# A change to a kernel

A Trainium2 kernel in raw Bass. Each change is traced through the code before it is run; then its result is given, and at the end why.

## The inputs

From the reference program:

~~~python
kernel_name = 'mk_seq_postln_d1_jaxref_r4_9fe9e4'
~~~

The reference program's inputs, by name, type and shape:

~~~text
L0_attn_X: float32 [8, 512, 256]
L0_attn_Wq: float32 [512, 256]
L0_attn_Wk: float32 [512, 256]
L0_attn_Wv: float32 [512, 256]
L0_attn_Wo: float32 [256, 512]
L0_attn_lq1: float32 [16, 16]
L0_attn_lk1: float32 [16, 16]
L0_attn_lq2: float32 [16, 16]
L0_attn_lk2: float32 [16, 16]
L0_attn_rms_scale: float32 [32]
L0_ffn_norm_gamma: float32 [256]
L0_ffn_slot_norm_gamma: float32 [256]
L0_ffn_slot_embeds: float32 [8, 128, 256]
L0_ffn_w1: float32 [8, 256, 1024]
L0_ffn_b1: float32 [8, 1024]
L0_ffn_w2: float32 [8, 1024, 256]
L0_ffn_b2: float32 [8, 256]
~~~

## The kernel

This version passes the check below. Parts that the changes do not touch are left out, as marked.

~~~python
import numpy as np
import concourse.bass as bass
from concourse import mybir
from contextlib import ExitStack
F32 = mybir.dt.float32
F32R = mybir.dt.float32r
ALU = mybir.AluOpType
ACT = mybir.ActivationFunctionType
AX = mybir.AxisListType
DBG = None
NB, N, D = 8, 512, 256
H, DH, DV = 16, 16, 32
E, S, HID = 8, 128, 1024
M = E * S
HD = H * DV
P = 128
NT, DC, HG = N // P, D // P, HD // P
STEPS = 2 * HG
HC = HID // P
LAMBDA_INIT = 0.8
EPS = 1e-5
NEG = -1e30
S_START = 3
START = 1
PARTS = ((0, 0), (0, 1), (1, 0))
STEP_ORDER = "aBBBBaapaaBBBBTapBBaSapapaapppp"
LAST_ORDER = "ppppppppXBqBBqBBBBqBBBppppppppqSqqmqmmqmmvwwnvfffnfvxxfnf22vfr2rD1frD2frD2cfrDsf12rDftc2rDfs12rDffDfscf1fsffcffff"
QK_ORDER = [k for hg in range(HG) for k in (hg, HG + hg)]
# ... lines 29 to 34 left out
def phase1_schedules():
# ... lines 36 to 39 left out
    def values(s):
        return [(kind, s, j) for kind in ("PVS", "PVV") for j in range(NT)] if s >= 0 else []
# ... lines 42 to 46 left out
    for s in range(STEPS - 1):
        turn += woven(STEP_ORDER, {
            "p": values(s - 1), "B": exponentials(s), "a": score(s + 2) if s + 2 < STEPS else [],
            "T": [("T", s + 1, 0)], "S": [("SQ", s // 2 - 1, 0)] if s and s % 2 == 0 else []})
    last = STEPS - 1
    turn += woven(LAST_ORDER, {
        "p": values(last - 1) + values(last), "B": exponentials(last), "S": [("SQ", HG - 1, 0)],
        "X": x_split, "t": [("T", 0, 0)], "q": projections, "v": v_units, "f": score(0) + score(1),
        "m": units("MS", 1) + units("MB", HG), "n": units("LN", 3), "w": units("WO", 2),
        "x": units("XNT", DC), "2": units("L2", E), "r": units("DN", E), "1": units("L1", NT),
        "c": units("CN", NT), "D": units("TD", E),
        "s": [("SL", a, b) for a in range(2) for b in range(DC)]})
# ... lines 59 to 66 left out
U_UNITS = [x for x in TURN if x[0] == "SL" or (x[0] in ("PVS", "PVV") and x[2] == NT - 1)]
# ... lines 68 to 88 left out
def layer(nc, t, out, stop_after=3):
    ctx = ExitStack()
    with ctx:
# ... lines 92 to 104 left out
        mask_a = keep("mask_a", [P, N])
# ... lines 106 to 108 left out
        w_qk = [keep(f"w_qk{hl}", [P, 2, DC, HD], F32R) for hl in range(2)]
        w_v = [keep(f"w_v{hl}", [P, DC, HD], F32R) for hl in range(2)]
        w_o = [keep(f"w_o{hl}", [P, HG, D], F32R) for hl in range(2)]
        sn_t = [keep(f"sn_t{hl}", [P, DC, M], F32R) for hl in range(2)]
        gamma = keep("gamma", [P, D])
        q_stack = keep("q_stack", [P, H, N], F32R)
        k_stack = keep("k_stack", [P, H, N], F32R)
        v_sb = keep("v_sb", [P, NT, HD])
        xn_t = [keep(f"xn_t{hl}", [P, DC, N], F32R) for hl in range(2)]
        x_raw = keep("x_raw", [P, DC, N])
        x_res = keep("x_res", [P, NT, D])
# ... lines 120 to 123 left out
        small = keep("small", [P, 80])
# ... lines 125 to 128 left out
        x_t, stage, on, disp, e_c, xn = [], [], [], [], [], []
        for hl in range(2):
            tensor, at = place(f"x_t{hl}", [P, DC, N], F32R, at)
            x_t.append(tensor)
        for k in range(3):
            tensor, at = place(f"stage{k}", [P, 2, N], F32R, at)
            stage.append(tensor)
        for hl in range(2):
            tensor, at = place(f"on{hl}", [P, HG, N], F32R, at)
# ... lines 138 to 140 left out
        for hl in range(2):
            tensor, at = place(f"disp{hl}", [P, NT, M], F32R, at)
            disp.append(tensor)
        for k in range(2):
            tensor, at = place(f"e_c{k}", [P, M], F32, at)
            e_c.append(tensor)
        assert at <= top[0]
        r_at = top[0]
        o_sb, a2 = place("o_sb", [P, HG, N], F32, r_at)
        o_tmp, a2 = place("o_tmp", [P, 2, N], F32, a2)
        o_sq, a2 = place("o_sq", [P, HG, N], F32, a2)
        xn_f, a3 = place("xn_f", [P, NT, D], F32, r_at)
        slots = nc.alloc_sbuf_tensor_at("slots", [P, DC, 512], F32, offset=r_at)
        for hl in range(2):
            tensor, a3 = place(f"xn{hl}", [P, NT, D], F32R, a3)
            xn.append(tensor)
        ed_t, a3 = place("ed_t", [P, 4, N], F32, a3)
        assert max(a2, a3) <= nc.sbuf_usable_end, (max(a2, a3), nc.sbuf_usable_end)
        raw_at = p_at
        w_qk_raw, raw_at = place("w_qk_raw", [P, 2, DC, HD], F32, raw_at)
        w_v_raw, raw_at = place("w_v_raw", [P, DC, HD], F32, raw_at)
        w_o_raw, raw_at = place("w_o_raw", [P, HG, D], F32, raw_at)
        slot_raw, raw_at = place("slot_raw", [P, E, D], F32, raw_at)
        slot_n, raw_at = place("slot_n", [P, E, D], F32, raw_at)
        slot_gamma, raw_at = place("slot_gamma", [P, D], F32, raw_at)
        rms_col, raw_at = place("rms_col", [P, 1], F32, raw_at)
        lam_in, raw_at = place("lam_in", [P, 4, HG, DH], F32, raw_at)
        lam_sum, raw_at = place("lam_sum", [P, 2, HG], F32, raw_at)
        assert raw_at <= nc.sbuf_usable_end
        psum = ctx.enter_context(nc.psum_tensor("psum", [P, 8, 512], F32))
        qk_scr = nc.dram_tensor("qk_scr", [2, 2, HD, N], F32, **({"kind": DBG} if DBG else {})).ap()
        x_scr = nc.dram_tensor("x_scr", [NB, P, NT, D], F32, **({"kind": DBG} if DBG else {})).ap()
        ec_scr = nc.dram_tensor("ec_scr", [NB, NT, P, M], F32, **({"kind": DBG} if DBG else {})).ap()
        sl_scr = nc.dram_tensor("sl_scr", [E, DC, P, NB, S], F32, **({"kind": DBG} if DBG else {})).ap()
        eo_scr = nc.dram_tensor("eo_scr", [NB, S, E, D], F32, **({"kind": DBG} if DBG else {})).ap()
        start_scr = nc.dram_tensor("start_scr", [2, 16, 16], F32).ap()
        def lo_part(eng, lo, src, hi):
            return eng.tensor_tensor(lo, src, hi.bitcast(F32), ALU.subtract)
        slot_in, const_in, pro_dve, pro_pool, pro_const, pro_act, pro_pe = (
            sem(x) for x in ("slot_in", "const_in", "pro_dve", "pro_pool", "pro_const", "pro_act", "pro_pe"))
        slot_loads = [(slot_raw, t["slot"]), (slot_gamma, t["slot_gamma"]), (ident, t["ident"])]
        const_loads = [(w_qk_raw, t["w_qk"]), (w_v_raw, t["w_v"]), (lam_in, t["lam_in"]),
                       (w_o_raw, t["w_o"]), (rms_col, t["rms_col"]), (mask_a, t["mask_a"]),
                       (head_mean, t["head_mean"]), (head_rows, t["head_rows"]), (gamma, t["gamma"])]
        SN_UNITS = [(c, g) for c in range(DC) for g in range(2)]
        def sn_bank(n):
            return psum[:, n, :]
        squares_ready, slot_ready, dots_ready = 1, 4, 6
        with nc.Block() as block:
            @block.sync
            def _(sp):
                for dst, src in slot_loads:
# ... lines 193 to 199 left out
            def _(dve):
                v = nc.vector
                n = [0]
                def link(ins):
                    n[0] += 1
                    ins.then_inc(pro_dve, 1)
                    dve.wait_ge(pro_dve, n[0])
                v.memset(ones[:], 1.0)
                dve.wait_ge(slot_in, 16 * len(slot_loads))
                for e in range(E):
                    ins = v.tensor_tensor_reduce(
                        out=slot_n[:, e], in0=slot_raw[:, e], in1=slot_raw[:, e], scale=1.0, scalar=0.0,
                        op0=ALU.mult, op1=ALU.add, accum_out=small[:, e:e + 1])
                link(ins)
                assert n[0] == squares_ready
                dve.wait_ge(pro_pool, 1)
                link(v.tensor_scalar(small[:, 8:16], small[:, 8:16], 1e-12, float(D) ** -0.5,
                                     ALU.max, ALU.mult))
                link(v.reciprocal(small[:, 16:24], small[:, 8:16]))
                for e in range(E):
                    ins = v.scalar_tensor_tensor(slot_n[:, e], slot_raw[:, e], small[:, 16 + e:17 + e],
                                                 slot_gamma[:], ALU.mult, ALU.mult)
                link(ins)
                assert n[0] == slot_ready
                dve.wait_ge(const_in, 16 * len(const_loads))
                link(v.tensor_tensor(lam_in[:, 0:2], lam_in[:, 0:2], lam_in[:, 2:4], ALU.mult))
                link(v.reduce_sum(lam_sum[:], lam_in[:, 0:2], AX.X))
                assert n[0] == dots_ready
                v.tensor_copy(w_qk[0][:], w_qk_raw[:])
                link(v.tensor_copy(w_v[0][:], w_v_raw[:]))
                lo_part(v, w_qk[1][:], w_qk_raw[:], w_qk[0][:])
                lo_part(v, w_v[1][:], w_v_raw[:], w_v[0][:])
                link(v.tensor_scalar(w_o_raw[:], w_o_raw[:], rms_col[:, 0:1], 1.0 - LAMBDA_INIT,
                                     ALU.mult, ALU.mult))
                link(v.tensor_copy(w_o[0][:], w_o_raw[:]))
# ... lines 235 to 240 left out
                link(v.tensor_tensor(neg_lam[:], lam_sum[:, 1, :], lam_sum[:, 0, :], ALU.subtract))
                link(v.tensor_scalar(neg_lam[:], neg_lam[:], -LAMBDA_INIT, None, ALU.add))
            @block.gpsimd
            def _(pool):
# ... lines 245 to 247 left out
                g.memset(small[:, 40:48], 0.5).then_inc(pro_const, 1)
                pool.wait_ge(pro_const, 1)
                pool.wait_ge(pro_dve, squares_ready)
                g.tensor_tensor(small[:, 8:16], small[:, 0:8], small[:, 40:48], ALU.pow)\
# ... lines 252 to 255 left out
            def _(act):
                for k, (c, g) in enumerate(SN_UNITS):
                    act.wait_ge(pro_pe, k + 1)
                    nc.scalar.activation(sn_t[0][:, c, 512 * g:512 * g + 512], sn_bank(k), ACT.Copy)\
                        .then_inc(pro_act, 1)
                act.wait_ge(pro_dve, dots_ready)
                nc.scalar.activation(lam_sum[:], lam_sum[:], ACT.Exp).then_inc(pro_act, 1)
            @block.tensor
            def _(pe):
                pe.wait_ge(pro_dve, slot_ready)
                for k, (c, g) in enumerate(SN_UNITS):
                    for e in range(4):
                        last = nc.tensor.transpose(sn_bank(k)[:, P * e:P * e + P],
                                                   slot_n[:, 4 * g + e, P * c:P * c + P], ident[:])
                    last.then_inc(pro_pe, 1)
        (w_ready, w_dve, w_act, s_ready, s_done, u_ready, u_dve, u_act, xt_in, xt_split, qk_hi, stack_first, stack_rest,
         xres_in, masked, o_ready, squares, o_squared, r_ready, on_ready, stats_ready, rstd_ready, x_ready,
         sq_ready, norm_ready, xn_ready, xnt_hi, gneg_ready, ed_ready, td_hi, cneg_ready,
         ec_ready, x_out, chain_d, chain_p) = (sem(x) for x in (
             "w_ready w_dve w_act s_ready s_done u_ready u_dve u_act xt_in xt_split qk_hi stack_first stack_rest "
             "xres_in masked o_ready squares o_squared r_ready on_ready stats_ready rstd_ready x_ready "
             "sq_ready norm_ready xn_ready xnt_hi gneg_ready ed_ready td_hi cneg_ready "
             "ec_ready x_out chain_d chain_p").split())
        stage_out = [sem(f"stage_out{k}") for k in range(3)]
        m_row_in = [sem(f"m_row_in{k}") for k in range(2)]
        slots_out = [sem(f"slots_out{k}") for k in range(DC)]
        ec_out = [sem(f"ec_out{k}") for k in range(2)]
        STAGE_USES = [len(range(k, 8, 3)) for k in range(3)]
        stacks = (q_stack, k_stack)
        STACK_PARTS = ((0, 0, 1), (0, 1, 0))
        def last_turn(i):
            return isinstance(i, int) and i == NB - 1
        def ahead(i):
            return isinstance(i, int) and i < 0
        def w_units(i):
            return W_FIRST if ahead(i) else W_LAST if last_turn(i) else W_UNITS
        def w_seq(i, kind, a, b=0):
            return w_units(i).index((kind, a, b))
        def s_seq(kind, a, b=0):
            return S_UNITS.index((kind, a, b))
        def u_seq(kind, a, b=NT - 1):
            return U_UNITS.index((kind, a, b))
# ... lines 298 to 327 left out
        def u_by_dve(i, n):
            return u_dve, i * U_DVE + read_by(U_UNITS, u_reader, "dve", n) + START
        def u_by_act(i, n):
            return u_act, i * U_ACT + read_by(U_UNITS, u_reader, "act", n) + START
        def u_free(i, n):
            by = u_by_dve if u_reader(U_UNITS[n - 2]) == "dve" else u_by_act
# ... lines 334 to 338 left out
        r_rms = o_tmp[:, 0, :]
        with nc.Block() as block:
            @block.tensor
            def _(pe):
# ... lines 343 to 347 left out
                def turn(i, schedule):
                    for kind, a, b in schedule:
                        if kind == "QK":
                            qk, hg = a // HG, a % HG
# ... lines 352 to 356 left out
                            products(w_unit(i, n), [
                                (w_qk[x][:, qk, c, P * hg:P * hg + P], x_t[y][:, c, :])
                                for c in range(DC) for x, y in PARTS]).then_inc(w_ready, 1)
                        elif kind == "VP":
# ... lines 361 to 363 left out
                            products(w_unit(i, n), [
                                (x_t[x][:, c, P * a:P * a + P], w_v[y][:, c, :])
                                for c in range(DC) for x, y in PARTS]).then_inc(w_ready, 1)
                        elif kind == "A":
# ... lines 368 to 374 left out
                            r, hg = 64 * (a % 2), a // 2
                            for h, qt, col in A_PIECES[b]:
                                keys = P * (qt + 1)
                                last = mm(w_unit(i, n)[:, col:col + keys],
                                          q_stack[r:r + 49, 4 * hg + h, P * qt:P * qt + P],
                                          k_stack[r:r + 49, 4 * hg + h, 0:keys], start=True, stop=True)
# ... lines 381 to 388 left out
                        elif kind == "B":
# ... lines 390 to 393 left out
                            r, hg = 64 * (a % 2), a // 2
                            for h, j, col in b_pieces(b):
                                q0 = P * j
                                last = mm(s_bank(n)[:, col:col + N - q0],
                                          k_stack[r:r + 50, 4 * hg + h, q0:q0 + P],
                                          q_stack[r:r + 50, 4 * hg + h, q0:N], start=True, stop=True)
                            last.then_inc(s_ready, 1)
                        elif kind in ("PVS", "PVV"):
                            n = u_seq(kind, a, NT - 1)
# ... lines 403 to 405 left out
                            hg = a // 2
                            for h in range(4):
                                unit, col = p_piece(h, b)
                                q0 = P * b
                                stationary = (ones[:] if kind == "PVS" else
                                              v_sb[:, b, DV * (4 * hg + h):DV * (4 * hg + h) + DV])
                                last = mm(u_bank(n)[DV * h:DV * h + DV, q0:N], stationary,
                                          p_sb[a % 2][:, unit, col:col + N - q0],
# ... lines 414 to 416 left out
                        elif kind == "MS":
# ... lines 418 to 420 left out
                            for hg in range(HG):
                                last = mm(w_unit(i, n)[DV * hg:DV * hg + DV, :], head_mean[:],
                                          o_sq[:, hg, :], start=True, stop=True, skip_group_check=True)
# ... lines 424 to 431 left out
                        elif kind == "WO":
# ... lines 433 to 437 left out
                            for k in range(2):
                                qt = 2 * a + k
                                last = products(w_unit(i, n)[:, D * k:D * k + D], [
                                    (on[x][:, hg, P * qt:P * qt + P], w_o[y][:, hg, :])
                                    for hg in range(HG) for x, y in PARTS])
                            last.then_inc(w_ready, 1)
                        elif kind == "XNT":
# ... lines 445 to 447 left out
                            pe.wait_ge(xn_ready, 2 * i + 1)
# ... lines 449 to 452 left out
                        elif kind == "L2":
# ... lines 454 to 457 left out
                            products(s_bank(n), [
                                (sn_t[x][:, c, P * a:P * a + P], xn_t[y][:, c, :])
                                for c in range(DC) for x, y in PARTS]).then_inc(s_ready, 1)
                        elif kind == "L1":
                            for k in range(2):
                                n = s_seq(kind, a, k)
                                pe.wait_ge(*s_free(i, n))
                                products(s_bank(n), [
                                    (xn_t[x][:, c, P * a:P * a + P], sn_t[y][:, c, 512 * k:512 * k + 512])
                                    for c in range(DC) for x, y in PARTS]).then_inc(s_ready, 1)
                        elif kind == "TD":
# ... lines 469 to 471 left out
                            pe.wait_ge(ed_ready, i * E + a + 1)
                            for k in range(NT):
                                last = nc.tensor.transpose(w_unit(i, n)[:, P * k:P * k + P],
                                                           ed_t[:, a % 4, P * k:P * k + P], ident[:])
                            last.then_inc(w_ready, 1)
                        elif kind == "SL":
                            n = u_seq(kind, a, b)
# ... lines 479 to 481 left out
                            if (a, b) == (0, 0):
                                pe.wait_ge(xn_ready, 2 * i + 2)
# ... lines 484 to 487 left out
                with pe.Fori(0, NB - 1) as i:
                    turn(i, TURN)
                turn(NB - 1, LAST)
            @block.sync
            def _(sp):
                def turn(i, schedule):
                    for kind, a, b in schedule:
# ... lines 495 to 504 left out
                        elif kind == "QK":
                            sp.wait_ge(*w_by_dve(i, w_seq(i, kind, a) + 1))
                            qk, hg, pos = a // HG, a % HG, QK_ORDER.index(a)
                            sp.dma_start(qk_scr[qk, :, P * hg:P * hg + P, :].rearrange("l p n -> p l n"),
                                         stage[pos % 3][:].bitcast(F32)).then_inc(stage_out[pos % 3], 16)
                            if pos in (1, 7):
# ... lines 511 to 518 left out
                                for q in range(2):
                                    view = qk_scr[q].rearrange("l (h m r) n -> l m r h n", m=2, r=DH)
# ... lines 521 to 533 left out
                        elif kind == "XNT" and a == 0:
                            sp.wait_ge(x_ready, i + 1)
                            sp.nop(nofuse=True)
                            sp.dma_start(x_scr[bass.ds(i, 1)].rearrange("o p k d -> p (o k) d"), x_res[:])\
                                .then_inc(x_out, 16)
                        elif kind == "SL":
                            sp.wait_ge(*u_by_act(i, u_seq(kind, a, b) + 1))
                            sp.nop(nofuse=True)
                            sp.dma_start(
                                sl_scr[4 * a:4 * a + 4, b, :, bass.ds(i, 1), :]
                                .rearrange("e p o s -> p (e o) s"),
                                slots[:, b, :].rearrange("p (e s) -> p e s", e=4)).then_inc(slots_out[b], 16)
                        elif kind == "CN":
                            sp.wait_ge(ec_ready, i * NT + a + 1)
                            sp.nop(nofuse=True)
                            sp.dma_start(ec_scr[bass.ds(i, 1), a].rearrange("o p m -> (o p) m"),
                                         e_c[a % 2][:]).then_inc(ec_out[a % 2], 16)
                    if ahead(i):
                        return
                    sp.wait_ge(xn_ready, 2 * i + 2)
                    sp.nop(nofuse=True)
                    for c in range(DC):
# ... lines 556 to 563 left out
                with sp.Fori(0, NB - 1) as i:
                    turn(i, TURN)
                turn(NB - 1, LAST)
            @block.scalar
            def _(act):
                ac = nc.scalar.activation
                def turn(i, schedule):
                    for kind, a, b in schedule:
                        if kind in W_READER:
                            n = w_seq(i, kind, a, b)
                        if kind == "QK":
# ... lines 575 to 579 left out
                            ac(stage[pos % 3][:, 0, :], w_unit(i, n), ACT.Copy).then_inc(qk_hi, 1)
                        elif kind == "VP":
                            act.wait_ge(*w_made(i, n))
                            ac(v_sb[:, a, :], w_unit(i, n), ACT.Copy).then_inc(w_act, 1)
                        elif kind == "T":
                            act.wait_ge(*w_made(i, n))
                            ac(m_row[:, a % 2, :], w_unit(i, n)[0:16, 0:P], ACT.Copy).then_inc(w_act, 1)
                        elif kind == "B":
# ... lines 588 to 591 left out
                            ac(p_sb[a % 2][:, b // 2, 512 * (b % 2):512 * (b % 2) + 512], s_bank(n),
                               ACT.Exp, scale=float(DH) ** -0.5).then_inc(s_done, 1)
                        elif kind in ("PVS", "PVV") and a % 2 == 0 and b == NT - 1:
                            n = u_seq(kind, a)
# ... lines 596 to 598 left out
                            ac(o_tmp[:, 0 if kind == "PVS" else 1, :], u_bank(n), ACT.Copy)\
                                .then_inc(u_act, 1)
                        elif kind == "SQ":
                            act.wait_ge(o_ready, i * HG + a + 1)
                            ac(o_sq[:, a, :], o_sq[:, a, :], ACT.Square, scale=EPS ** 0.5)
                            ac(o_tmp[:, 1, :], o_sb[:, a, :], ACT.Square).then_inc(squares, 1)
                        elif kind == "MS":
                            act.wait_ge(*w_made(i, n))
                            ac(r_rms, w_unit(i, n), ACT.Sqrt).then_inc(w_act, 1)
                        elif kind == "XNT":
                            act.wait_ge(*w_made(i, n))
                            ac(xn_t[0][:, a, :], w_unit(i, n), ACT.Copy).then_inc(xnt_hi, 1)
                        elif kind == "L2":
                            n = s_seq(kind, a)
                            if a >= 4:
                                act.wait_ge(*w_made(i, w_seq(i, "TD", a - 4)))
                            act.wait_ge(gneg_ready, i * E + a + 1)
                            ac(ed_t[:, a % 4, :], s_bank(n), ACT.Exp, bias=small[:, 16 + a:17 + a],
                               accum_out=small[:, 24 + a:25 + a]).then_inc(s_done, 1)
                        elif kind == "L1":
                            if a >= 2:
                                act.wait_ge(ec_out[a % 2], 32 * i + 16)
                            act.wait_ge(cneg_ready, i * NT + a + 1)
                            for k in range(2):
                                ac(e_c[a % 2][:, 512 * k:512 * k + 512], s_bank(s_seq(kind, a, k)), ACT.Exp,
                                   bias=small[:, 44 + a:45 + a],
                                   accum_out=small[:, 68 + 2 * a + k:69 + 2 * a + k]).then_inc(s_done, 1)
                        elif kind == "TD":
                            if a == 0 and not last_turn(i):
                                for k in range(3):
                                    act.wait_ge(stage_out[k], 16 * (i + 2) * STAGE_USES[k])
                            act.wait_ge(*w_made(i, n))
                            ac(disp[0][:, :, P * a:P * a + P], w_unit(i, n).rearrange("p (k m) -> p k m", m=P),
                               ACT.Copy).then_inc(td_hi, 1)
                        elif kind == "SL":
                            n = u_seq(kind, a, b)
                            if a:
                                act.wait_ge(slots_out[b], 32 * i + 16)
                            act.wait_ge(u_ready, i * NU + n + 1)
                            ac(slots[:, b, :], u_bank(n), ACT.Copy).then_inc(u_act, 1)
                act.sem_inc(s_done, S_START)
                act.sem_inc(u_act, START)
                turn(-1, FIRST)
                with act.Fori(0, NB - 1) as i:
                    turn(i, TURN)
                turn(NB - 1, LAST)
            @block.gpsimd
            def _(pool):
                g = nc.gpsimd
                def turn(i, schedule):
                    for kind, a, b in schedule:
                        if kind == "B":
                            pool.wait_ge(*s_by_act(i, s_seq(kind, a, b) + 1))
                            pool.nop(nofuse=True)
                            unit = p_sb[a % 2][:, b // 2, 512 * (b % 2):512 * (b % 2) + 512]
                            firsts = [col // P for _, _, col in b_pieces(b)]
                            tiles = unit.rearrange("p (k n) -> p k n", n=P)[
                                :, 0::(firsts[-1] or NT), :]
                            g.affine_select(out=tiles, in_=tiles, compare_op=ALU.is_ge, fill=0.0, base=0,
                                            pattern=[[0, tiles.shape[1]], [1, P]],
                                            channel_multiplier=-1).then_inc(masked, 1)
                        elif kind == "SQ":
                            pool.wait_ge(squares, i * HG + a + 1)
                            g.tensor_tensor(o_sq[:, a, :], o_sq[:, a, :], o_tmp[:, 1, :], ALU.add)\
                                .then_inc(o_squared, 1)
                        elif kind == "WO" and a == 1:
                            pool.wait_ge(stats_ready, i + 1)
                            pool.nop(nofuse=True)
                            g.tensor_scalar(small[:, 0:4], aggr[:, :, 1], EPS, None, ALU.add)\
                                .then_inc(chain_p, 1)
                            pool.wait_ge(chain_p, i + 1)
                            g.tensor_tensor(small[:, 4:8], small[:, 0:4], powers[:, 0:4], ALU.pow)\
                                .then_inc(rstd_ready, 1)
                            pool.wait_ge(sq_ready, i + 1)
                            g.tensor_tensor(small[:, 56:60], sumsq[:], powers[:, 4:8], ALU.pow)\
                                .then_inc(norm_ready, 1)
                pool.sem_inc(o_squared, START)
                turn(-1, FIRST)
                with pool.Fori(0, NB - 1) as i:
                    turn(i, TURN)
                turn(NB - 1, LAST)
            @block.vector
            def _(dve):
                v = nc.vector
                LINKS = 28
                def turn(i, schedule):
                    n_links = [0]
                    def link(ins):
                        n_links[0] += 1
                        ins.then_inc(chain_d, 1)
                        dve.wait_ge(chain_d, i * LINKS + n_links[0])
                    for kind, a, b in schedule:
                        if kind in W_READER:
                            n = w_seq(i, kind, a, b)
                        if kind == "XS":
                            if not ahead(i):
                                dve.wait_ge(u_ready, i * NU + u_seq("PVV", STEPS - 2) + 1)
                            dve.wait_ge(xt_in, 16 * (i + 1) + 16)
                            v.tensor_copy(x_t[0][:], x_raw[:]).then_inc(xt_split, 1)
                            dve.wait_ge(xt_split, 2 * (i + 1) + 1)
                            lo_part(v, x_t[1][:], x_raw[:], x_t[0][:]).then_inc(xt_split, 1)
                        elif kind == "QK":
# ... lines 701 to 704 left out
                        elif kind == "A":
                            dve.wait_ge(*w_made(i, n))
                            dve.nop(nofuse=True)
                            for h, qt, col in A_PIECES[b]:
                                keys = P * (qt + 1)
                                last = v.tensor_tensor_reduce(
                                    out=w_unit(i, n)[:, col:col + keys], in0=w_unit(i, n)[:, col:col + keys],
                                    in1=mask_a[:, N - keys:N], scale=1.0, scalar=-3e38, op0=ALU.add,
                                    op1=ALU.max, accum_out=m_col[:, a, 4 * h + qt:4 * h + qt + 1])
                            last.then_inc(w_dve, 1)
                        elif kind == "PVS" and a % 2 and b == NT - 1:
                            n = u_seq(kind, a)
                            dve.wait_ge(*u_by_act(i, n))
                            dve.wait_ge(u_ready, i * NU + n + 1)
                            v.tensor_tensor(o_sq[:, a // 2, :], o_tmp[:, 0, :], u_bank(n), ALU.mult)
                            v.tensor_tensor(o_tmp[:, 1, :], o_tmp[:, 1, :], u_bank(n), ALU.mult)\
                                .then_inc(u_dve, 1)
                        elif kind == "PVV" and a % 2 and b == NT - 1:
                            n, hg = u_seq(kind, a), a // 2
                            dve.wait_ge(*u_by_dve(i, n))
                            dve.wait_ge(u_ready, i * NU + n + 1)
                            v.scalar_tensor_tensor(o_tmp[:, 0, :], u_bank(n), neg_lam[:, hg:hg + 1],
                                                   o_tmp[:, 0, :], ALU.mult, ALU.mult).then_inc(u_dve, 1)
                            dve.wait_ge(*u_by_dve(i, n + 1))
                            v.tensor_tensor(o_sb[:, hg, :], o_tmp[:, 0, :], o_tmp[:, 1, :], ALU.add)\
                                .then_inc(o_ready, 1)
                        elif kind == "MS":
                            dve.wait_ge(*w_by_act(i, n + 1))
                            v.reciprocal(r_rms, r_rms).then_inc(r_ready, 1)
                        elif kind == "MB":
                            dve.wait_ge(*w_made(i, n))
                            v.tensor_tensor(o_sb[:, a, :], o_sb[:, a, :], w_unit(i, n), ALU.mult)\
                                .then_inc(w_dve, 1)
                            dve.wait_ge(*w_by_dve(i, n + 1))
                            link(v.tensor_copy(on[0][:, a, :], o_sb[:, a, :]))
                            lo_part(v, on[1][:, a, :], o_sb[:, a, :], on[0][:, a, :]).then_inc(on_ready, 1)
                        elif kind == "WO":
                            if a == 0:
                                dve.wait_ge(xres_in, 16 * i + 16)
                            dve.wait_ge(*w_made(i, n))
                            x2 = x_res[:, 2 * a:2 * a + 2, :]
                            v.tensor_tensor(x2, x2, w_unit(i, n).rearrange("p (k d) -> p k d", d=D), ALU.add)\
# ... lines 747 to 750 left out
                            if a == 1:
                                link(last)
# ... lines 753 to 756 left out
                        elif kind == "LN" and a == 0:
                            dve.wait_ge(rstd_ready, i + 1)
                            for k in range(NT):
                                last = v.tensor_scalar(x_res[:, k, :], x_res[:, k, :], aggr[:, k, 0:1],
                                                       small[:, 4 + k:5 + k], ALU.subtract, ALU.mult)
                            last.then_inc(x_ready, 1)
                            dve.wait_ge(x_ready, i + 1)
                            for k in range(NT):
                                last = v.tensor_tensor_reduce(
                                    out=xn_f[:, k, :], in0=x_res[:, k, :], in1=x_res[:, k, :], scale=1.0,
                                    scalar=0.0, op0=ALU.mult, op1=ALU.add, accum_out=sumsq[:, k:k + 1])
                            last.then_inc(sq_ready, 1)
                        elif kind == "LN" and a == 1:
                            dve.wait_ge(norm_ready, i + 1)
                            link(v.tensor_scalar(small[:, 56:60], small[:, 56:60], 1e-12,
                                                 float(D) ** -0.5, ALU.max, ALU.mult))
                            link(v.reciprocal(small[:, 0:4], small[:, 56:60]))
                            for k in range(NT):
                                last = v.scalar_tensor_tensor(xn_f[:, k, :], x_res[:, k, :],
                                                              small[:, k:k + 1], gamma[:],
                                                              ALU.mult, ALU.mult)
                            last.then_inc(xn_ready, 1)
                        elif kind == "LN":
                            dve.wait_ge(xn_ready, 2 * i + 1)
                            link(v.tensor_copy(xn[0][:], xn_f[:]))
                            lo_part(v, xn[1][:], xn_f[:], xn[0][:]).then_inc(xn_ready, 1)
                        elif kind == "XNT":
                            dve.wait_ge(xnt_hi, 2 * i + a + 1)
                            lo_part(v, xn_t[1][:, a, :], w_unit(i, n), xn_t[0][:, a, :]).then_inc(w_dve, 1)
                        elif kind == "L2":
                            dve.wait_ge(s_ready, i * NS + s_seq(kind, a) + 1)
                            v.reduce_max(small[:, 16 + a:17 + a], s_bank(s_seq(kind, a)), AX.X,
                                         negate=True).then_inc(gneg_ready, 1)
                        elif kind == "DN":
                            dve.wait_ge(*s_by_act(i, s_seq("L2", a) + 1))
                            link(v.reciprocal(small[:, 32 + a:33 + a], small[:, 24 + a:25 + a]))
                            v.tensor_scalar(ed_t[:, a % 4, :], ed_t[:, a % 4, :], small[:, 32 + a:33 + a],
                                            None, ALU.mult).then_inc(ed_ready, 1)
                        elif kind == "L1":
                            for k in range(2):
                                n, col = s_seq(kind, a, k), 60 + 2 * a + k
                                dve.wait_ge(s_ready, i * NS + n + 1)
                                last = v.reduce_max(small[:, col:col + 1], s_bank(n), AX.X)
                            link(last)
                            v.reduce_max(small[:, 44 + a:45 + a], small[:, 60 + 2 * a:62 + 2 * a], AX.X,
                                         negate=True).then_inc(cneg_ready, 1)
                        elif kind == "CN":
                            dve.wait_ge(*s_by_act(i, s_seq("L1", a, 1) + 1))
                            link(v.reduce_sum(small[:, 48 + a:49 + a], small[:, 68 + 2 * a:70 + 2 * a], AX.X))
                            link(v.reciprocal(small[:, 52 + a:53 + a], small[:, 48 + a:49 + a]))
                            v.tensor_scalar(e_c[a % 2][:], e_c[a % 2][:], small[:, 52 + a:53 + a], None,
                                            ALU.mult).then_inc(ec_ready, 1)
                        elif kind == "TD":
                            hi, lo = (disp[hl][:, :, P * a:P * a + P] for hl in range(2))
                            dve.wait_ge(td_hi, i * E + a + 1)
                            lo_part(v, lo, w_unit(i, n).rearrange("p (k m) -> p k m", m=P), hi)\
                                .then_inc(w_dve, 1)
                    assert ahead(i) or n_links[0] == LINKS, n_links[0]
                dve.sem_inc(u_dve, START)
                turn(-1, FIRST)
                with dve.Fori(0, NB - 1) as i:
                    turn(i, TURN)
                turn(NB - 1, LAST)
        if stop_after == 1:
            return
        at = base
        w1_raw, at = place("w1_raw", [P, DC, HID], F32, at)
        w2_raw, at = place("w2_raw", [P, HC, D], F32, at)
        sl_raw, at = place("sl_raw", [P, DC, NB * S], F32, at)
        w1_p, w2_p, sl_p, h_p, h_f, b1_sb, b2_sb, eo_sb = [[], []], [[], []], [[], []], [[], []], [], [], [], []
        for k in range(2):
            for hl in range(2):
                tensor, at = place(f"w1_p{k}{hl}", [P, DC, HID], F32R, at)
                w1_p[k].append(tensor)
                tensor, at = place(f"w2_p{k}{hl}", [P, HC, D], F32R, at)
                w2_p[k].append(tensor)
                tensor, at = place(f"sl_p{k}{hl}", [P, DC, NB * S], F32R, at)
# ... lines 834 to 840 left out
            tensor, at = place(f"b2_sb{k}", [P, D], F32, at)
            b2_sb.append(tensor)
            tensor, at = place(f"eo_sb{k}", [P, 2, D], F32, at)
# ... lines 844 to 851 left out
        PAIRS = E // 2
# ... lines 853 to 865 left out
        with nc.Block() as block:
            @block.sync
            def _(sp):
                def load(expert, k, biases_used=True):
                    one = bass.ds(expert, 1)
                    sources = [t["w1"][one].rearrange("o (c p) h -> p (o c) h", p=P),
                               sl_scr[one].rearrange("o c p b s -> p (o c) (b s)"),
# ... lines 873 to 888 left out
                load(E - 1, 1)
            @block.gpsimd
            def _(pool):
                for k in range(2):
                    pool.dma_start(start_scr[k], ident[0:16, 0:16]).then_inc(eo_out[k], 16 * START)
                with pool.Fori(0, PAIRS) as i:
                    for n, (_, k, hf, u) in enumerate(EO_UNITS):
# ... lines 896 to 898 left out
                        pool.dma_start(eo_scr[b0:b0 + 2, :, bass.ds(2 * i + k, 1), :]
# ... lines 900 to 904 left out
            def _(pe):
# ... lines 906 to 910 left out
                with pe.Fori(0, PAIRS) as i:
                    for kind, k, hf, u in PAIR_ORDER:
                        if kind == "H":
# ... lines 914 to 917 left out
                            for q in range(2):
                                hc = 2 * u + q
                                last = products(s_unit(n)[:, q, :], [
                                    (w1_p[k][x][:, c, P * hc:P * hc + P],
                                     sl_p[k][y][:, c, 512 * hf:512 * hf + 512])
                                    for c in range(DC) for x, y in PARTS])
                            last.then_inc(h_ready, 1)
                        elif kind == "EO":
# ... lines 926 to 930 left out
                            for q in range(2):
                                s0 = P * (2 * u + q)
                                last = products(w_bank(n)[:, D * q:D * q + D], [
# ... lines 934 to 952 left out
            def _(dve):
# ... lines 954 to 960 left out
                def turn(i, more):
                    for kind, k, hf, u in PAIR_ORDER:
# ... lines 963 to 973 left out
                        else:
# ... lines 975 to 977 left out
                            for q in range(2):
                                last = v.tensor_tensor(eo_sb[n % 2][:, q, :],
                                                       w_bank(n)[:, D * q:D * q + D], b2_sb[k][:], ALU.add)
# ... lines 981 to 992 left out
        for k in range(2):
            tensor, at = place(f"ec_in{k}", [P, NT, M], F32, at)
            ec_in.append(tensor)
            tensor, at = place(f"eo_in{k}", [P, E, D], F32, at)
            eo_in.append(tensor)
            tensor, at = place(f"x_in{k}", [P, NT, D], F32, at)
            x_in.append(tensor)
            for hl in range(2):
                tensor, at = place(f"ec_p{k}{hl}", [P, E, N], F32R, at)
                ec_p[k].append(tensor)
                tensor, at = place(f"eo_p{k}{hl}", [P, E, D], F32R, at)
# ... lines 1004 to 1017 left out
        PREPARE3 = [("ES", 0, 0)] + [("TE", 0, u) for u in range(E)]
        ORDER3 = woven("YTTYETTYTTYTT", {"Y": [("Y", 0, u) for u in range(NT)], "E": [("ES", 1, 0)],
                                         "T": [("TE", 1, u) for u in range(E)]})
        ORDER3 += [("LN", 0, 0)]
        def batches(fori, work):
            work(-1, 1, -1, [(kind, 1, u) for kind, _, u in PREPARE3])
            with fori(0, NB // 2 - 1) as i:
                for k in range(2):
                    work(2 * i + k, k, i, ORDER3)
            work(NB - 2, 0, NB // 2 - 1, ORDER3)
            work(NB - 1, 1, NB // 2 - 1, [x for x in ORDER3 if x[1] == 0])
        with nc.Block() as block:
            @block.sync
            def _(sp):
                def load(batch, k, pair, reused=True):
                    one = bass.ds(batch, 1)
                    if reused:
                        sp.wait_ge(te_done, E * (batch - 1) + START)
                        sp.nop(nofuse=True)
                    sp.dma_start(ec_in[k][:], ec_scr[one].rearrange("o k p m -> p (o k) m"))\
# ... lines 1038 to 1041 left out
                    sp.dma_start(eo_in[k][:], eo_scr[one].rearrange("o s e d -> (o s) e d"))\
# ... lines 1043 to 1046 left out
                    sp.dma_start(x_in[k][:], x_scr[one].rearrange("o p k d -> p (o k) d"))\
# ... lines 1048 to 1050 left out
                with sp.Fori(0, NB // 2 - 1) as i:
# ... lines 1052 to 1054 left out
            def _(pool):
                g = nc.gpsimd
                with pool.Fori(0, NB // 2) as i:
                    for k in range(2):
                        pool.wait_ge(stats3_ready, 2 * i + k + 1)
                        pool.nop(nofuse=True)
                        g.tensor_scalar(var3[:, k, :], aggr3[:, k, :, 1], EPS, None, ALU.add)\
# ... lines 1062 to 1069 left out
                for k in range(2):
                    pool.wait_ge(out_stored[k], 16 * NB // 2)
            @block.tensor
            def _(pe):
                mm = nc.tensor.matmul
                def work(batch, k, pair, order):
                    for kind, ahead_by, u in order:
                        if kind == "TE":
# ... lines 1078 to 1080 left out
                            pe.wait_ge(te_done, E * b + max(u - 1, 0) + START)
# ... lines 1082 to 1085 left out
                        elif kind == "Y":
                            if u == 0:
                                pe.wait_ge(te_done, E * batch + E + START)
                                pe.wait_ge(eo_split, batch + 1)
                            pe.wait_ge(y_done, NT * batch + max(u - 1, 0) + START)
                            pairs = [(ec_p[k][x][:, j, P * u:P * u + P], eo_p[k][y][:, j, :])
                                     for j in range(E) for x, y in PARTS]
                            for q, (stationary, moving) in enumerate(pairs):
                                last = mm(u_bank(u)[:, 0:D], stationary, moving, start=q == 0,
# ... lines 1095 to 1098 left out
            def _(act):
                def work(batch, k, pair, order):
                    for kind, ahead_by, u in order:
                        b, kb, pb = batch + 1, 1 - k, pair + k
                        if kind == "ES":
# ... lines 1104 to 1106 left out
                            nc.scalar.activation(eo_p[kb][0][:], eo_in[kb][:], ACT.Copy).then_inc(eo_hi, 1)
                        elif kind == "TE":
                            act.wait_ge(te_ready, E * b + u + 1)
                            nc.scalar.activation(ec_p[kb][0][:, u, :], w_bank(u), ACT.Copy)\
# ... lines 1111 to 1113 left out
            def _(dve):
# ... lines 1115 to 1117 left out
                def work(batch, k, pair, order):
                    for kind, ahead_by, u in order:
# ... lines 1120 to 1123 left out
                        elif kind == "TE":
                            dve.wait_ge(te_hi, E * b + u + 1)
                            lo_part(v, ec_p[kb][1][:, u, :], w_bank(u), ec_p[kb][0][:, u, :])\
                                .then_inc(te_done, 1)
                        elif kind == "Y":
# ... lines 1129 to 1132 left out
                            v.tensor_tensor(x, x, u_bank(u)[:, 0:D], ALU.add).then_inc(y_done, 1)
# ... lines 1134 to 1142 left out
                        else:
                            dve.wait_ge(rstd3_ready, batch + 1)
                            for q in range(NT):
                                last = v.tensor_scalar(x_in[k][:, q, :], x_in[k][:, q, :],
                                                       aggr3[:, k, q, 0:1], rstd3[:, k, q:q + 1],
                                                       ALU.subtract, ALU.mult)
                            last.then_inc(ln_done, 1)
                batches(dve.Fori, work)
def layouts(L0_attn_X, L0_attn_Wq, L0_attn_Wk, L0_attn_Wv, L0_attn_Wo, L0_attn_lq1, L0_attn_lk1,
# ... lines 1152 to 1158 left out
    arrays = {
# ... lines 1160 to 1164 left out
        "gamma": np.broadcast_to(L0_ffn_norm_gamma, (P, D)),
        "slot_gamma": np.broadcast_to(L0_ffn_slot_norm_gamma, (P, D)),
        "slot": L0_ffn_slot_embeds.transpose(1, 0, 2),
        "w1": L0_ffn_w1, "w2": L0_ffn_w2,
        "b1": L0_ffn_b1.reshape(E, HC, P).transpose(0, 2, 1),
        "b2": np.broadcast_to(L0_ffn_b2[:, None, :], (E, P, D)),
# ... lines 1171 to 1174 left out
        "mask_a": np.concatenate([np.zeros((P, N - P)), np.where(rows[None] > rows[:, None], NEG, 0.0)],
# ... lines 1176 to 1178 left out
def kernel(**inputs):
# ... lines 1180 to 1183 left out
    t = {k: nc.dram_tensor("in_" + k, v.shape, F32, kind="ExternalInput").ap() for k, v in arrays.items()}
    out = nc.dram_tensor("out", (NB, N, D), F32, kind="ExternalOutput").ap()
# ... lines 1186 to 1188 left out
~~~

## The check

Each version is built for the chip and then run in the instruction-level simulator with its race detector on. The run must end, and the outputs must be finite and agree with the reference within bounds. A version can fail by a data race, a semaphore race, a deadlock, NaN or inf, wrong values, a read of memory that it has not written, or a refusal by the build. The simulator fills memory that was never written with NaN and refuses most reads of bytes that still belong to an earlier tile.

## Change 1, to the kernel above

~~~diff
--- before.py
+++ after.py
@@ -270,11 +270,11 @@
                     last.then_inc(pro_pe, 1)
         (w_ready, w_dve, w_act, s_ready, s_done, u_ready, u_dve, u_act, xt_in, xt_split, qk_hi, stack_first, stack_rest,
          xres_in, masked, o_ready, squares, o_squared, r_ready, on_ready, stats_ready, rstd_ready, x_ready,
-         sq_ready, norm_ready, xn_ready, xnt_hi, gneg_ready, ed_ready, td_hi, cneg_ready,
+         sq_ready, norm_ready, xn_ready, xnt_hi, gneg_ready, dscale_ready, cscale_ready, ed_ready, td_hi, cneg_ready,
          ec_ready, x_out, chain_d, chain_p) = (sem(x) for x in (
              "w_ready w_dve w_act s_ready s_done u_ready u_dve u_act xt_in xt_split qk_hi stack_first stack_rest "
              "xres_in masked o_ready squares o_squared r_ready on_ready stats_ready rstd_ready x_ready "
-             "sq_ready norm_ready xn_ready xnt_hi gneg_ready ed_ready td_hi cneg_ready "
+             "sq_ready norm_ready xn_ready xnt_hi gneg_ready dscale_ready cscale_ready ed_ready td_hi cneg_ready "
              "ec_ready x_out chain_d chain_p").split())
         stage_out = [sem(f"stage_out{k}") for k in range(3)]
         m_row_in = [sem(f"m_row_in{k}") for k in range(2)]
@@ -623,6 +623,14 @@
                                 ac(e_c[a % 2][:, 512 * k:512 * k + 512], s_bank(s_seq(kind, a, k)), ACT.Exp,
                                    bias=small[:, 44 + a:45 + a],
                                    accum_out=small[:, 68 + 2 * a + k:69 + 2 * a + k]).then_inc(s_done, 1)
+                        elif kind == "DN":
+                            act.wait_ge(dscale_ready, i * E + a + 1)
+                            ac(ed_t[:, a % 4, :], ed_t[:, a % 4, :], ACT.Copy, scale=small[:, 32 + a:33 + a])\
+                                .then_inc(ed_ready, 1)
+                        elif kind == "CN":
+                            act.wait_ge(cscale_ready, i * NT + a + 1)
+                            ac(e_c[a % 2][:], e_c[a % 2][:], ACT.Copy, scale=small[:, 52 + a:53 + a])\
+                                .then_inc(ec_ready, 1)
                         elif kind == "TD":
                             if a == 0 and not last_turn(i):
                                 for k in range(3):
@@ -657,6 +665,10 @@
                             g.affine_select(out=tiles, in_=tiles, compare_op=ALU.is_ge, fill=0.0, base=0,
                                             pattern=[[0, tiles.shape[1]], [1, P]],
                                             channel_multiplier=-1).then_inc(masked, 1)
+                        elif kind == "PVV" and a % 2 and b == NT - 1:
+                            pool.wait_ge(*u_by_dve(i, u_seq(kind, a) + 1))
+                            g.tensor_tensor(o_sb[:, a // 2, :], o_tmp[:, 0, :], o_tmp[:, 1, :], ALU.add)\
+                                .then_inc(o_ready, 1)
                         elif kind == "SQ":
                             pool.wait_ge(squares, i * HG + a + 1)
                             g.tensor_tensor(o_sq[:, a, :], o_sq[:, a, :], o_tmp[:, 1, :], ALU.add)\
@@ -680,7 +692,7 @@
             @block.vector
             def _(dve):
                 v = nc.vector
-                LINKS = 28
+                LINKS = 16
                 def turn(i, schedule):
                     n_links = [0]
                     def link(ins):
@@ -725,9 +737,6 @@
                             dve.wait_ge(u_ready, i * NU + n + 1)
                             v.scalar_tensor_tensor(o_tmp[:, 0, :], u_bank(n), neg_lam[:, hg:hg + 1],
                                                    o_tmp[:, 0, :], ALU.mult, ALU.mult).then_inc(u_dve, 1)
-                            dve.wait_ge(*u_by_dve(i, n + 1))
-                            v.tensor_tensor(o_sb[:, hg, :], o_tmp[:, 0, :], o_tmp[:, 1, :], ALU.add)\
-                                .then_inc(o_ready, 1)
                         elif kind == "MS":
                             dve.wait_ge(*w_by_act(i, n + 1))
                             v.reciprocal(r_rms, r_rms).then_inc(r_ready, 1)
@@ -789,9 +798,8 @@
                                          negate=True).then_inc(gneg_ready, 1)
                         elif kind == "DN":
                             dve.wait_ge(*s_by_act(i, s_seq("L2", a) + 1))
-                            link(v.reciprocal(small[:, 32 + a:33 + a], small[:, 24 + a:25 + a]))
-                            v.tensor_scalar(ed_t[:, a % 4, :], ed_t[:, a % 4, :], small[:, 32 + a:33 + a],
-                                            None, ALU.mult).then_inc(ed_ready, 1)
+                            v.reciprocal(small[:, 32 + a:33 + a], small[:, 24 + a:25 + a])\
+                                .then_inc(dscale_ready, 1)
                         elif kind == "L1":
                             for k in range(2):
                                 n, col = s_seq(kind, a, k), 60 + 2 * a + k
@@ -803,9 +811,8 @@
                         elif kind == "CN":
                             dve.wait_ge(*s_by_act(i, s_seq("L1", a, 1) + 1))
                             link(v.reduce_sum(small[:, 48 + a:49 + a], small[:, 68 + 2 * a:70 + 2 * a], AX.X))
-                            link(v.reciprocal(small[:, 52 + a:53 + a], small[:, 48 + a:49 + a]))
-                            v.tensor_scalar(e_c[a % 2][:], e_c[a % 2][:], small[:, 52 + a:53 + a], None,
-                                            ALU.mult).then_inc(ec_ready, 1)
+                            v.reciprocal(small[:, 52 + a:53 + a], small[:, 48 + a:49 + a])\
+                                .then_inc(cscale_ready, 1)
                         elif kind == "TD":
                             hi, lo = (disp[hl][:, :, P * a:P * a + P] for hl in range(2))
                             dve.wait_ge(td_hi, i * E + a + 1)
~~~

### Trace

1. Hunks in order.
   - Semaphores `dscale_ready` and `cscale_ready` are added to the unpacked tuple and to the name string.
   - Scalar queue: a "DN" branch scales `ed_t[:, a % 4, :]` by `small[:, 32 + a]` and increments `ed_ready`. A "CN" branch scales `e_c[a % 2]` by `small[:, 52 + a]` and increments `ec_ready`.
   - Pool queue: a "PVV" branch (odd a, b == 3) adds `o_tmp[:, 0]` and `o_tmp[:, 1]` into `o_sb[:, a // 2]` and increments `o_ready`.
   - Vector queue: `LINKS` goes from 28 to 16. The o_sb add and its `u_by_dve(i, n + 1)` wait are removed.
   - Vector DN: the reciprocal increments `dscale_ready`, with no link and no scaling.
   - Vector CN: the reciprocal increments `cscale_ready`, with no link and no scaling.

2. Names. Both lists insert the two names between `gneg_ready` and `ed_ready`, in the same order, so the unpacking lines up.

3. LINKS. HD = 512, so HG = 4, NT = 4, E = 8 and STEPS = 8. Old links are MB 4, WO 1, LN 1 two, LN 2 one, DN 8, L1 4 and CN 8, which makes 28. New links lose 8 in DN and 4 in CN, which makes 16. The assert holds and the `i * LINKS` waits stay consistent.

4. DN on the scalar queue: are its operands complete? L2's Exp writes `ed_t` and `small[:, 24 + a]` with `.then_inc(s_done, 1)`. Vector waits `s_by_act(i, s_seq("L2", a) + 1)`, runs the reciprocal and increments `dscale_ready`. Scalar waits `dscale_ready >= i * E + a + 1`, with eight increments per turn. The chain scalar to vector to scalar orders both the write of `ed_t` and the write of the scale. PE still waits `ed_ready >= i * E + a + 1` before TD. For a = 4, L2 waits for TD 0, and the LAST_ORDER tail `22vfr2rD1frD2frD2` puts DN 0 (the first r) before TD 0 (the first D) and before the fifth "2". No cycle arises here. The operand form is legal: the Trainium skill's page "ScalarE: Activation LUTs" says scale may be a per-partition pointer operand.

5. CN on the scalar queue. L1's two Exps increment `s_done`. Vector waits for them, the reduce is linked before the reciprocal, and `cscale_ready` gates the scalar Copy. The store waits `ec_ready`. In the tail the order is 1, c, 1, c, 1, c, 1, c, so CN 0 is issued before L1 2, whose wait is `ec_out[0] >= 32 * i + 16`. That store's own wait is only for CN 0, which is already ahead of L1 2 on the scalar queue. This closes.

6. The add on Pool: are its inputs complete? `pool.wait_ge(*u_by_dve(i, u_seq(kind, a) + 1))` is the same target the removed vector wait used, and it covers the two products of PVS and the product of PVV. All operands are SBUF, so Pool touches no PSUM. The data side closes.

7. The position of the add on Pool raises a separate question: does anything earlier on that queue need `o_ready`? Pool walks the schedule in order and stops at each wait. Its SQ branch is `pool.wait_ge(squares, i * HG + a + 1)`. `squares` is incremented only by scalar's SQ branch, which begins `act.wait_ge(o_ready, i * HG + a + 1)`. After the change the printed code increments `o_ready` only in Pool's PVV branch. So PVV(2a+1, 3) must stand before SQ(a) in the schedule.

8. Schedule by hand. Step s receives `"p": values(s - 1)` and `"S": [("SQ", s // 2 - 1, 0)] if s and s % 2 == 0`. For s = 2, S is SQ 0 and p is values(1): PVS 1 with j = 0..3, then PVV 1 with j = 0..3, eight items. STEP_ORDER is `aBBBBaapaaBBBBTapBBaSapapaapppp`. Counting p's: two stand before S, and six after it (`ap`, `ap`, `aapppp`). The eight p's match the eight values, and the ten B's match 5120 columns in 512-column units, which supports one item per letter. The body of `woven` is left out; the reading rests on these matching counts. PVV(1, 3) is therefore the eighth p, the last item of step 2, well after SQ 0.

9. Turn i = 0 at step 2. `o_ready` is 0, since no odd step's PVV has been reached: values(0) in step 1 has a = 0, which fails `a % 2`. Scalar reaches SQ 0 and waits `o_ready >= 1`. Pool has masked the ten B units of step 2, then reaches SQ 0 and waits `squares >= 1`. Vector continues to PVV(1, 3) and increments `u_dve`, but no longer increments `o_ready`. The Pool add for PVV(1, 3) is behind Pool's own SQ wait. Scalar waits for Pool, and Pool waits for scalar.

10. Could another increment release it? `pool.sem_inc(o_squared, START)` raises `o_squared`, not `squares` or `o_ready`. The prologue of the scalar queue raises `s_done` and `u_act` only. The FIRST turn runs with i = -1; its contents are left out, but a PVV in it would need `u_by_dve(-1, ...)`, and target arithmetic of `i * HG + a + 1` leaves no spare count for turn 0. No rescue is visible.

11. Did the old code have the same cycle? There the add sat on the vector queue, which has no SQ branch. Scalar stalled at SQ 0 while PE finished the remaining p's and vector did the add. PVS 1 and PVV 1 use exponentials of step 1, all issued and masked earlier, and no B follows S in step 2. `o_ready` rose, scalar squared, Pool proceeded. The move of the add to Pool is what closes the cycle.

12. Other places: SQ 1 (s = 4) and SQ 2 (s = 6) have the same inversion. SQ 3 in LAST_ORDER follows sixteen p's, so PVV(7, 3) precedes it and that one alone would be fine. Whether the scalar queue's a-even copies wait on `o_ready` before overwriting `o_tmp` is left out, but step 9 stops the run before that matters.

13. Ranking. The DN and CN moves close through `dscale_ready` and `cscale_ready`. The add on Pool does not: at SQ 0 of the first turn Pool waits on `squares` and scalar on `o_ready`, on every timing, because both are fixed queue orders. No earlier race, bad operand or unwritten read was found. The forecast is a hang, with the remaining doubt in the unprinted `woven`.

Verdict before the run: it deadlocks (chance of passing: 5 in 100).

### Result

The version deadlocked.

~~~text
DeadlockException: Deadlock detected!
simulate(): machine quiescent with 10 timeline(s) still parked — deadlock:
  Core 0: ACT waits for PL, PL waits for ACT.
  The program has branches, so an instruction said to be still to come may never run.
  Core 0: ACT is stuck at I-3577 (Activation, kernel.py:603): o_ready (Sem122) is 0 and must be >= 1. PL I-4551 (TensorTensor, kernel.py:670) would add 1, but comes 2 instructions after I-4545, where PL is stuck; 7 more instructions would add to it.
  Core 0: PL is stuck at I-4545 (TensorTensor, kernel.py:674): squares (Sem123) is 0 and must be >= 1. ACT I-3578 (Activation, kernel.py:604) would add 1, but comes 1 instruction after I-3577, where ACT is stuck; 7 more instructions would add to it.
  Core 0: DVE is stuck at I-5399 (EventSemaphore, just before kernel.py:722): w_ready (Sem107) is 67 and must be >= 68. PE I-396 (Matmult, kernel.py:378) adds 1 on each pass of its loop, and PE is stuck in that loop at I-809; 200 more instructions would add to it.
  Core 0: PE is stuck at I-809 (Matmult, kernel.py:397): s_done (Sem111) is 33 and must be >= 34. ACT I-3429 (Activation, kernel.p
~~~

## Trying a fix

Steps 7 to 9 found it: ACT at line 603 waits for `o_ready` 1, PL at line 674 for `squares` 1, with the add at line 670 still behind. SQ 1 and SQ 2 share the inversion. The add must precede the `squares` wait on Pool.

~~~diff
--- before.py
+++ after.py
@@ -666,9 +666,8 @@
                                             pattern=[[0, tiles.shape[1]], [1, P]],
                                             channel_multiplier=-1).then_inc(masked, 1)
-                        elif kind == "PVV" and a % 2 and b == NT - 1:
-                            pool.wait_ge(*u_by_dve(i, u_seq(kind, a) + 1))
-                            g.tensor_tensor(o_sb[:, a // 2, :], o_tmp[:, 0, :], o_tmp[:, 1, :], ALU.add)\
+                        elif kind == "SQ":
+                            pool.wait_ge(*u_by_dve(i, u_seq("PVV", 2 * a + 1) + 1))
+                            g.tensor_tensor(o_sb[:, a, :], o_tmp[:, 0, :], o_tmp[:, 1, :], ALU.add)\
                                 .then_inc(o_ready, 1)
-                        elif kind == "SQ":
                             pool.wait_ge(squares, i * HG + a + 1)
                             g.tensor_tensor(o_sq[:, a, :], o_sq[:, a, :], o_tmp[:, 1, :], ALU.add)\
~~~

Pool now issues the add before its own `squares` wait, so ACT gets `o_ready` and releases Pool. Each SQ a uses PVV 2a + 1, giving four increments per turn. The wait is no stronger than the old chain through ACT. ACT's SQ precedes later overwrites of `o_tmp`. The remaining risk is a reuse of `o_sb` bytes, or of `ed_t` and `e_c`, guarded by left-out waits; the unchanged vector counts likely cover it. Chance of passing: 85 in 100.

The patched version passed the check.

The run confirms that the early add ends the stall at SQ 0 and at the later SQ units, with the add still on Pool. It also covers the DN and CN scaling on scalar. The forecast put the reuse of `o_sb`, `ed_t` and `e_c` down to left-out waits. Within a turn, printed waits guard two of them: scalar's L2 waits for TD a - 4 before it rewrites `ed_t`, and its L1 waits for `ec_out` before it rewrites `e_c`. For the reuse of these bytes from one turn to the next and that of the bytes of `o_sb`, the pass reports no race but does not show which wait orders them. Pool already waited at SQ, so the patch gives up no part of the change. The patched version was not run on a chip.

## Why change 1 failed

The deciding rule comes from the code: each engine walks the schedule in order, and a wait holds everything issued after it on that queue.

Before the change the add sat on the vector queue, which has no SQ branch, so vector could raise `o_ready` while scalar and Pool both stood in SQ. A chip would hang too: the Trainium skill's page "Debugging Trainium Hangs" lists unsatisfiable semaphore waits as a cause.

The trace in hindsight. The verdict of a deadlock was right, and steps 7 to 9 decided it.

Step 8 rested on the left-out body of `woven`, and step 10 on the left-out `FIRST`. The message bears out both: the Pool add comes after the stuck wait, and `o_ready` is 0.

Steps 4 and 5, on the scaling moved to scalar, and the `o_tmp` doubt of step 12 lay beyond the stall in the first run. The patched version keeps the moved scaling and the Pool add, and it ran to the end with no race reported.

To carry over. When a producer moves to another in-order queue, list the waits that precede it there in schedule order, and check that none needs, through other engines, the increment that the moved instruction is still to give. A wait that needs only increments given by earlier instructions does no harm: in the patched version the `squares` wait of SQ 0 stands before the add of SQ 1, but needs only the add of SQ 0.
